# Residual-plus-bias add of the routed low-rank FFN moved from GpSimd to the Vector engine, and the one-off initialisation of the attention stage's operand buffers split between the Vector and Scalar engines

A Trainium2 kernel in raw Bass, reviewed for correctness before it was run.

## The reference

~~~python
import numpy as np
import jax
import jax.numpy as jnp
def _softmax(x, axis=-1):
    return jax.nn.softmax(x, axis=axis)
def _gelu(x):
    return jax.nn.gelu(x, approximate=True)
def _silu(x):
    return jax.nn.silu(x)
def _sigmoid(x):
    return jax.nn.sigmoid(x)
def _layernorm(x, axis=-1, eps=1e-05):
    m = jnp.mean(x, axis=axis, keepdims=True)
    v = jnp.var(x, axis=axis, keepdims=True)
    return (x - m) / jnp.sqrt(v + eps)
def _scatter_add(tgt, idx, src, axis=0):
    return tgt.at[idx].add(src)
def _segment_sum(src, seg, n):
    return jax.ops.segment_sum(src, seg, n)
kernel_name = 'mk_macaron_d2_jaxref_r8_e49966'
def setup_inputs(seed: int=0):
    np.random.seed(seed)
    _w = jnp.asarray
    def _L0_attn_setup():
        import jax, jax.numpy as jnp
        import numpy as np
        import math
        B, T, D = (2, 256, 128)
        N_HEADS = 16
        D_HEAD = D // N_HEADS
        def _rope_tables(t, d_head, dtype=jnp.float32):
            theta = 1.0 / 10000.0 ** (jnp.arange(0, d_head, 2, dtype=jnp.float32) / d_head)
            angles = jnp.outer(jnp.arange(t, dtype=jnp.float32), theta)
            angles = jnp.concatenate([angles, angles], axis=-1)
            return (jnp.cos(angles).astype(dtype), jnp.sin(angles).astype(dtype))
        def _rotate_half(x):
            half = x.shape[-1] // 2
            return jnp.concatenate([-x[..., half:], x[..., :half]], axis=-1)
        def _apply_rope(x, cos, sin):
            return x * cos[None, None] + _rotate_half(x) * sin[None, None]
        key = jax.random.key(seed)
        k1, k2, k3, k4 = jax.random.split(key, 4)
        s_in = 1.0 / math.sqrt(D)
        return {'x': jax.random.normal(k1, (B, T, D), dtype=jnp.float32), 'w_qkv': jax.random.normal(k2, (D, 3 * D), dtype=jnp.float32) * s_in, 'w_out': jax.random.normal(k3, (D, D), dtype=jnp.float32) * s_in, 'b_out': jax.random.normal(k4, (D,), dtype=jnp.float32) * 0.01}
    _L0_attn_in = _L0_attn_setup()
    def _L0_ffn_setup():
        import jax, jax.numpy as jnp
        import numpy as np
        TOP_K = 2
        key = jax.random.key(seed)
        k0, k1, k2, k3, k4 = jax.random.split(key, 5)
        B, S, D, H, E = (4, 256, 128, 256, 8)
        x = jax.random.normal(k0, (B, S, D), dtype=jnp.float32)
        router_w = jax.random.normal(k1, (E, D), dtype=jnp.float32) * D ** (-0.5)
        w_gate = jax.random.normal(k2, (E, D, H), dtype=jnp.float32) * D ** (-0.5)
        w_up = jax.random.normal(k3, (E, D, H), dtype=jnp.float32) * D ** (-0.5)
        w_down = jax.random.normal(k4, (E, H, D), dtype=jnp.float32) * H ** (-0.5)
        return {'x': x, 'router_w': router_w, 'w_gate': w_gate, 'w_up': w_up, 'w_down': w_down}
    _L0_ffn_in = _L0_ffn_setup()
    def _L1_attn_setup():
        import jax, jax.numpy as jnp
        import numpy as np
        import math
        DK = 128
        key = jax.random.key(seed)
        k1, k2 = jax.random.split(key)
        x = jax.random.normal(k1, (4, 256, 128), dtype=jnp.float32)
        W = jax.random.normal(k2, (128, 3 * DK), dtype=jnp.float32) * (1.0 / math.sqrt(128))
        b = jnp.zeros((3 * DK,), dtype=jnp.float32)
        return {'x': x, 'W': W, 'b': b}
    _L1_attn_in = _L1_attn_setup()
    def _L1_ffn_setup():
        import jax, jax.numpy as jnp
        import numpy as np
        D_MODEL, D_FF, RANK = (128, 512, 32)
        B, S = (4, 512)
        key = jax.random.key(seed)
        ks = jax.random.split(key, 7)
        return {'x': jax.random.normal(ks[0], (B, S, D_MODEL), dtype=jnp.float32), 'U1': jax.random.normal(ks[1], (D_MODEL, RANK), dtype=jnp.float32) * 0.02, 'V1': jax.random.normal(ks[2], (RANK, D_FF), dtype=jnp.float32) * 0.02, 'b1': jnp.zeros((D_FF,), dtype=jnp.float32), 'U2': jax.random.normal(ks[3], (D_FF, RANK), dtype=jnp.float32) * 0.02, 'V2': jax.random.normal(ks[4], (RANK, D_MODEL), dtype=jnp.float32) * 0.02, 'b2': jnp.zeros((D_MODEL,), dtype=jnp.float32)}
    _L1_ffn_in = _L1_ffn_setup()
    _d = {'L0_attn_x': _L0_attn_in['x'], 'L0_attn_w_qkv': _L0_attn_in['w_qkv'], 'L0_attn_w_out': _L0_attn_in['w_out'], 'L0_attn_b_out': _L0_attn_in['b_out'], 'L0_ffn_router_w': _L0_ffn_in['router_w'], 'L0_ffn_w_gate': _L0_ffn_in['w_gate'], 'L0_ffn_w_up': _L0_ffn_in['w_up'], 'L0_ffn_w_down': _L0_ffn_in['w_down'], 'L1_attn_W': _L1_attn_in['W'], 'L1_attn_b': _L1_attn_in['b'], 'L1_ffn_U1': _L1_ffn_in['U1'], 'L1_ffn_V1': _L1_ffn_in['V1'], 'L1_ffn_b1': _L1_ffn_in['b1'], 'L1_ffn_U2': _L1_ffn_in['U2'], 'L1_ffn_V2': _L1_ffn_in['V2'], 'L1_ffn_b2': _L1_ffn_in['b2']}
    _x0 = _d['L0_attn_x']
    _d['L0_attn_x'] = jax.random.normal(jax.random.fold_in(jax.random.key(seed), 1), (8, 512, 128), dtype=_x0.dtype)
    del _x0
    return _d
def reference(L0_attn_x, L0_attn_w_qkv, L0_attn_w_out, L0_attn_b_out, L0_ffn_router_w, L0_ffn_w_gate, L0_ffn_w_up, L0_ffn_w_down, L1_attn_W, L1_attn_b, L1_ffn_U1, L1_ffn_V1, L1_ffn_b1, L1_ffn_U2, L1_ffn_V2, L1_ffn_b2):
    def _L0_attn_ref(x, w_qkv, w_out, b_out):
        import jax, jax.numpy as jnp
        import numpy as np
        import math
        B, T, D = (2, 256, 128)
        N_HEADS = 16
        D_HEAD = D // N_HEADS
        def _rope_tables(t, d_head, dtype=jnp.float32):
            theta = 1.0 / 10000.0 ** (jnp.arange(0, d_head, 2, dtype=jnp.float32) / d_head)
            angles = jnp.outer(jnp.arange(t, dtype=jnp.float32), theta)
            angles = jnp.concatenate([angles, angles], axis=-1)
            return (jnp.cos(angles).astype(dtype), jnp.sin(angles).astype(dtype))
        def _rotate_half(x):
            half = x.shape[-1] // 2
            return jnp.concatenate([-x[..., half:], x[..., :half]], axis=-1)
        def _apply_rope(x, cos, sin):
            return x * cos[None, None] + _rotate_half(x) * sin[None, None]
        b, t, d = x.shape
        qkv = x @ w_qkv
        qkv = qkv.reshape(b, t, 3, N_HEADS, D_HEAD)
        q = jnp.transpose(qkv[:, :, 0], (0, 2, 1, 3))
        k = jnp.transpose(qkv[:, :, 1], (0, 2, 1, 3))
        v = jnp.transpose(qkv[:, :, 2], (0, 2, 1, 3))
        cos, sin = _rope_tables(t, D_HEAD, x.dtype)
        q = _apply_rope(q, cos, sin)
        k = _apply_rope(k, cos, sin)
        scores = jnp.einsum('bhqd,bhkd->bhqk', q, k) / math.sqrt(D_HEAD)
        probs = jax.nn.softmax(scores, axis=-1)
        out = jnp.einsum('bhqk,bhkd->bhqd', probs, v)
        out = jnp.transpose(out, (0, 2, 1, 3)).reshape(b, t, d)
        return out @ w_out + b_out
    def _L0_ffn_ref(x, router_w, w_gate, w_up, w_down):
        import jax, jax.numpy as jnp
        import numpy as np
        TOP_K = 2
        B, S, D = x.shape
        E = router_w.shape[0]
        xt = x.reshape(-1, D)
        logits = xt @ router_w.T
        topk_vals, topk_idx = jax.lax.top_k(logits, TOP_K)
        g = jax.nn.sigmoid(topk_vals)
        g = g / (g.sum(axis=-1, keepdims=True) + 1e-10)
        out = jnp.zeros_like(xt)
        for e in range(E):
            ge = jnp.sum(jnp.where(topk_idx == e, g, jnp.zeros_like(g)), axis=-1)
            h = jax.nn.silu(xt @ w_gate[e]) * (xt @ w_up[e])
            out = out + ge[:, None] * (h @ w_down[e])
        return out.reshape(B, S, D)
    def _L1_attn_ref(x, W, b):
        import jax, jax.numpy as jnp
        import numpy as np
        import math
        DK = 128
        qkv = jnp.einsum('btc,cd->btd', x, W) + b
        q, k, v = jnp.split(qkv, 3, axis=-1)
        scale = 1.0 / math.sqrt(DK)
        weights = jnp.einsum('btc,bTc->btT', q, k) * scale
        T = weights.shape[-1]
        mask = jnp.tril(jnp.ones((T, T), dtype=jnp.float32))
        logits = jnp.where(mask == 0, jnp.float32(-9000000000000000.0), weights)
        attention = jax.nn.softmax(logits, axis=-1)
        values = jnp.einsum('btT,bTc->btc', attention, v)
        return values
    def _L1_ffn_ref(x, U1, V1, b1, U2, V2, b2):
        import jax, jax.numpy as jnp
        import numpy as np
        D_MODEL, D_FF, RANK = (128, 512, 32)
        B, S = (4, 512)
        P = jnp.einsum('bsd,dr->bsr', x, U1)
        H = jax.nn.gelu(jnp.einsum('bsr,rf->bsf', P, V1) + b1)
        Q = jnp.einsum('bsf,fr->bsr', H, U2)
        return jnp.einsum('bsr,rd->bsd', Q, V2) + b2
    x = L0_attn_x
    x = x + 0.5 * _L0_ffn_ref(_layernorm(x, axis=-1), L0_ffn_router_w, L0_ffn_w_gate, L0_ffn_w_up, L0_ffn_w_down)
    x = x + _L0_attn_ref(_layernorm(x, axis=-1), L0_attn_w_qkv, L0_attn_w_out, L0_attn_b_out)
    x = x + 0.5 * _L0_ffn_ref(_layernorm(x, axis=-1), L0_ffn_router_w, L0_ffn_w_gate, L0_ffn_w_up, L0_ffn_w_down)
    x = x + 0.5 * _L1_ffn_ref(_layernorm(x, axis=-1), L1_ffn_U1, L1_ffn_V1, L1_ffn_b1, L1_ffn_U2, L1_ffn_V2, L1_ffn_b2)
    x = x + _L1_attn_ref(_layernorm(x, axis=-1), L1_attn_W, L1_attn_b)
    x = x + 0.5 * _L1_ffn_ref(_layernorm(x, axis=-1), L1_ffn_U1, L1_ffn_V1, L1_ffn_b1, L1_ffn_U2, L1_ffn_V2, L1_ffn_b2)
    return x
_drawn_inputs = setup_inputs
def setup_inputs(seed=0):
    import zlib
    import numpy as np
    out = dict(_drawn_inputs(seed))
    spreads = {'L1_attn_b': (0.0, 0.1), 'L1_ffn_b1': (0.0, 0.8), 'L1_ffn_b2': (0.0, 0.1)}
    factors = {'L0_attn_b_out': 2.739,
     'L1_ffn_U1': 8.0,
     'L1_ffn_V1': 8.0,
     'L1_ffn_U2': 8.0,
     'L1_ffn_V2': 8.0}
    for name, (base, spread) in spreads.items():
        noise = np.random.default_rng([zlib.crc32(name.encode()), seed]).standard_normal(out[name].shape)
        drawn = base * np.exp(spread * noise) if base else spread * noise
        out[name] = jnp.asarray(drawn.astype(out[name].dtype))
    for name, factor in factors.items():
        out[name] = (out[name] * factor).astype(out[name].dtype)
    return out
~~~

## The kernel before

This version passed the check below.

Parts that the change does not touch are left out, as marked.

~~~python
from contextlib import ExitStack
import concourse.bass as bass
from concourse import mybir
F32 = mybir.dt.float32
F32R = mybir.dt.float32r
I32 = mybir.dt.int32
U32 = mybir.dt.uint32
ALU = mybir.AluOpType
ACT = mybir.ActivationFunctionType
AX_X = mybir.AxisListType.X
P = 128
B, T, D = 8, 512, 128
NT = T // P
EPS = 1e-5
class Norm:
    def __init__(self, nc, ctx, name, src, const, xt_ps, x=None):
        self.nc, self.src, self.const, self.xt_ps = nc, src, const, xt_ps
        sb = lambda n, s, d=F32: ctx.enter_context(nc.sbuf_tensor(f"{name}_{n}", s, d))
        sem = lambda n: ctx.enter_context(nc.semaphore(f"{name}_{n}"))
        self.x = x or [sb(f"x{k}", [P, NT, D]) for k in range(2)]
        self.xn = [sb(f"xn{k}", [P, NT, D]) for k in range(2)]
        self.stats = [sb(f"stats{k}", [P, NT, 6]) for k in range(2)]
# ... lines 23 to 102 left out
def make_constants(nc, ctx):
    sb = lambda n, s, d=F32: ctx.enter_context(nc.sbuf_tensor(n, s, d))
    const = dict(eps=sb("eps", [P, 8]), minus_half=sb("minus_half", [P, 8]), ident=sb("ident", [P, P]))
    zeroed = ctx.enter_context(nc.semaphore("ident_zeroed"))
# ... lines 107 to 116 left out
R = 32
FF = 512
FC = FF // P
def make_ffn_weights(nc, ctx, U1, V1, b1, U2, V2, b2):
    sb = lambda n, s, d=F32: ctx.enter_context(nc.sbuf_tensor(f"ffn_{n}", s, d))
# ... lines 122 to 125 left out
    loaded = ctx.enter_context(nc.semaphore("ffn_weights_loaded"))
    split = ctx.enter_context(nc.semaphore("ffn_v1_split"))
    def load(pool):
# ... lines 129 to 136 left out
        pool.wait_ge(loaded, 15 * 16)
        nc.gpsimd.tensor_scalar_mul(w["v2_half"][:], w["v2"][:], 0.5).then_inc(split, 1)
        pool.wait_ge(split, 1)
        nc.gpsimd.tensor_scalar_mul(w["b2_half"][:], w["b2"][:], 0.5).then_inc(split, 1)
        pool.wait_ge(split, 2)
        nc.gpsimd.tensor_copy(w["v1_hi"][:], w["v1"][:]).then_inc(split, 1)
        pool.wait_ge(split, 3)
        for g in range(4):
            rows = slice(g * R, (g + 1) * R)
# ... lines 146 to 148 left out
            else:
                last = nc.gpsimd.tensor_copy(w["v1_stack"][rows, :], w["v1"][rows, :])
            last.then_inc(split, 1)
            pool.wait_ge(split, 4 + g)
    return w, load
def ffn_stage(nc, name, src, dst, const, w, routed=None):
    with ExitStack() as ctx:
        sb = lambda n, s, d=F32: ctx.enter_context(nc.sbuf_tensor(f"{name}_{n}", s, d))
        ps = lambda n, s: ctx.enter_context(nc.psum_tensor(f"{name}_{n}", s, F32))
        sem = lambda n: ctx.enter_context(nc.semaphore(f"{name}_{n}"))
# ... lines 159 to 169 left out
        low_ps = ps("low_ps", [P, T])
        out_ps = [ps(f"out_ps{k}", [P, NT, D]) for k in range(2)]
        xt_copied, rank_done, rank_hi, rank_lo = [sem(n) for n in ("xt_copied", "rank_done", "rank_hi", "rank_lo")]
        hid_done, gelu_done, low_done, low_copied = [sem(n) for n in ("hid_done", "gelu_done", "low_done", "low_copied")]
        out_done = sem("out_done")
        xb_done = [sem(f"xb_done{k}") for k in range(2)]
        y_done = [sem(f"y_done{k}") for k in range(2)]
        y_stored = [sem(f"y_stored{k}") for k in range(2)]
        dst_v = dst.rearrange("b (i p) d -> b p i d", p=P)
        with nc.Block() as block:
            @block.sync
            def _(sp):
                def iteration(t):
                    if at := t.after(3):
                        if routed:
                            norm.load(sp, at)
                        else:
                            norm.load(sp, at, xb_done)
                    if at := t.after(0):
                        sp.wait_ge(y_done[at.par], at.pair + 1)
                        sp.dma_start(dst_v[at.u], y[at.par][:]).then_inc(y_stored[at.par], 16)
                skewed(sp, iteration, lead=3)
                for par in range(2):
                    sp.wait_ge(y_stored[par], 16 * (B // 2))
            @block.gpsimd
            def _(pool):
                def iteration(t):
                    if routed and (at := t.after(3)):
                        norm.gather(pool, at)
                    if at := t.after(2):
                        norm.root(pool, at)
                        pool.wait_ge(norm.xn_done[at.par], at.pair + 1)
                        pool.wait_ge(y_done[at.par], at.pair)
                        nc.gpsimd.tensor_tensor(xb[at.par][:], norm.x[at.par][:],
                                                w["b2_half"][:].unsqueeze(1).to_broadcast([P, NT, D]),
                                                ALU.add).then_inc(xb_done[at.par], 1)
                skewed(pool, iteration, lead=3 if routed else 2)
            @block.tensor
            def _(pe):
                def iteration(t):
                    if at := t.after(0):
                        pe.wait_ge(rank_lo, at.u + 1)
                        for c in range(FC):
                            pe.wait_ge(gelu_done, at.u * FC + max(c - 1, 0))
                            nc.tensor.matmul(hid_ps[c % 2][:], w["v1_stack"][:, c * P:(c + 1) * P],
# ... lines 215 to 219 left out
                    if at := t.after(0):
# ... lines 221 to 225 left out
                        pe.wait_ge(low_copied, at.u + 1)
                        pe.wait_ge(y_done[at.par], at.pair)
                        for i in range(NT):
                            last = nc.tensor.matmul(out_ps[at.par][:, i, :], low[at.par][:, i * P:(i + 1) * P],
# ... lines 230 to 235 left out
            def _(act):
                def iteration(t):
# ... lines 238 to 245 left out
                    if at := t.after(1):
                        act.wait_ge(rank_done, at.u + 1)
                        nc.scalar.copy(rank[at.par][:], rank_ps[:]).then_inc(rank_hi, 1)
                    if at := t.after(0):
                        act.wait_ge(low_done, at.u + 1)
                        nc.scalar.copy(low[at.par][:], low_ps[:]).then_inc(low_copied, 1)
                    if at := t.after(2):
                        act.wait_ge(norm.xt_done[at.par], at.pair + 1)
                        nc.scalar.copy(xt[at.par][:], xt_ps[:]).then_inc(xt_copied, 1)
                skewed(act, iteration, lead=2)
            @block.vector
            def _(dve):
                def iteration(t):
# ... lines 259 to 268 left out
                        norm.take(dve, at)
                    if at := t.after(2):
                        norm.normalise(dve, at)
                    if at := t.after(0):
                        dve.wait_ge(out_done, at.u + 1)
                        dve.wait_ge(xb_done[at.par], at.pair + 1)
                        dve.wait_ge(y_stored[at.par], 16 * at.pair)
                        nc.vector.tensor_tensor(y[at.par][:], out_ps[at.par][:], xb[at.par][:],
                                                ALU.add).then_inc(y_done[at.par], 1)
                skewed(dve, iteration, lead=4 if routed else 2)
MASKED = -9000000000000000.0
def make_causal_weights(nc, ctx, W, bias):
    sb = lambda n, s, d=F32: ctx.enter_context(nc.sbuf_tensor(f"causal_{n}", s, d))
    w = dict(w=sb("w", [P, 3 * D]), bias=sb("bias", [P, 3]), bq=sb("bq", [P, 1]), bv=sb("bv", [P, D]),
             mask=sb("mask", [P, P]))
    loaded = ctx.enter_context(nc.semaphore("causal_weights_loaded"))
    made = ctx.enter_context(nc.semaphore("causal_constants_made"))
    def load(pool):
        pool.dma_start(w["w"][:], W).then_inc(loaded, 16)
# ... lines 288 to 299 left out
def causal_stage(nc, name, src, dst, const, w):
    SCALE = float(D) ** -0.5
    with ExitStack() as ctx:
        sb = lambda n, s, d=F32: ctx.enter_context(nc.sbuf_tensor(f"{name}_{n}", s, d))
        ps = lambda n, s: ctx.enter_context(nc.psum_tensor(f"{name}_{n}", s, F32))
        sem = lambda n: ctx.enter_context(nc.semaphore(f"{name}_{n}"))
# ... lines 306 to 332 left out
        with nc.Block() as block:
            @block.sync
            def _(sp):
                def iteration(t):
                    if at := t.after(3):
                        norm.load(sp, at, res_copied)
                    if at := t.after(0):
                        sp.wait_ge(y_done[at.par], at.pair + 1)
                        sp.dma_start(dst_v[at.u], y[at.par][:]).then_inc(y_stored[at.par], 16)
                skewed(sp, iteration, lead=3)
# ... lines 343 to 415 left out
            def _(act):
# ... lines 417 to 423 left out
                def iteration(t):
# ... lines 425 to 440 left out
                    if ahead := t.after(2):
                        act.wait_ge(norm.xt_done[ahead.par], ahead.pair + 1)
                        nc.scalar.copy(xt[ahead.par][:], xt_ps[:]).then_inc(xt_copied, 1)
                skewed(act, iteration, lead=2)
            @block.vector
            def _(dve):
                def row_max(at, i):
                    n = (i + 1) * P
                    dve.wait_ge(score_done, at.u * NT + i + 1)
                    nc.vector.tensor_tensor(score_ps[i % 2][:, i * P:n], score_ps[i % 2][:, i * P:n],
                                            w["mask"][:], ALU.add).then_inc(mask_added, 1)
                    dve.wait_ge(mask_added, at.u * NT + i + 1)
                    nc.vector.tensor_reduce(neg_max[at.par][:, i:i + 1], score_ps[i % 2][:, 0:n], AX_X, ALU.max,
                                            negate=True).then_inc(max_done, 1)
                def iteration(t):
# ... lines 456 to 463 left out
                    if nxt:
                        dve.wait_ge(k_done, nxt.u + 1)
                        nc.vector.tensor_scalar(k_[nxt.par][:], k_ps[:], w["bias"][:, 1:2], None,
                                                ALU.add).then_inc(k_copied, 1)
                    if now:
                        row_max(now, 3)
                    if nxt:
                        dve.wait_ge(v_done, nxt.u + 1)
                        nc.vector.tensor_tensor(v[nxt.par][:], qv_ps[:].rearrange("p (i d) -> p i d", i=NT),
                                                w["bv"][:].unsqueeze(1).to_broadcast([P, NT, D]),
                                                ALU.add).then_inc(v_copied, 1)
                    if ahead:
                        norm.normalise(dve, ahead)
                    if now:
                        dve.wait_ge(exp_done, (now.u + 1) * NT)
                        nc.vector.reciprocal(inv_sum[now.par][:], row_sum[now.par][:]).then_inc(inv_done, 1)
                        dve.wait_ge(inv_done, now.u + 1)
                        dve.wait_ge(value_done, (now.u + 1) * NT)
                        dve.wait_ge(res_copied[now.par], now.pair + 1)
                        dve.wait_ge(y_stored[now.par], 16 * now.pair)
                        for i in range(NT):
                            last = nc.vector.scalar_tensor_tensor(
                                y[now.par][:, i, :], out_ps[:, i, :], inv_sum[now.par][:, i:i + 1],
                                res[now.par][:, i, :], ALU.mult, ALU.add)
                        last.then_inc(y_done[now.par], 1)
                skewed(dve, iteration, lead=2)
H = 16
DH = D // H
SLOTS = H // 2
PARTS = 4
MAX_ROW = PARTS * DH
KROWS = 64
HALF = SLOTS // 2
def make_heads_weights(nc, ctx, wqk, wv, wo, bo, cos, sin):
    sb = lambda n, s, d=F32: ctx.enter_context(nc.sbuf_tensor(f"heads_{n}", s, d))
    w = dict(qk=sb("qk", [P, 2, D]), rot=sb("rot", [P, 2, D]), v=sb("v", [P, D]), o=sb("o", [P, D]),
             bo=sb("bo", [P, D]), cos=sb("cos", [P, T]), sin=sb("sin", [P, T]), k_rest=sb("k_rest", [P, 1]))
    loaded = ctx.enter_context(nc.semaphore("heads_weights_loaded"))
    zeroed = ctx.enter_context(nc.semaphore("heads_k_rest_zeroed"))
    def load(pool):
        pool.dma_start(w["qk"][:], wqk).then_inc(loaded, 16)
        for n in range(2):
            rot = w["rot"][:, n, :].rearrange("p (a e c) -> p a e c", e=2, c=DH // 2 * SLOTS)
            plain = wqk[:, n, :].rearrange("p (a e c) -> p a e c", e=2, c=DH // 2 * SLOTS)
            for e in range(2):
                pool.dma_start(rot[:, :, e, :], plain[:, :, 1 - e, :]).then_inc(loaded, 16)
        pool.dma_start(w["v"][:], wv).then_inc(loaded, 16)
        pool.dma_start(w["o"][:], wo).then_inc(loaded, 16)
        pool.dma_start(w["bo"][:], bo.partition_broadcast(P)).then_inc(loaded, 16)
        pool.dma_start(w["cos"][:], cos).then_inc(loaded, 16)
        pool.dma_start(w["sin"][:], sin).then_inc(loaded, 16)
        nc.gpsimd.memset(w["k_rest"][:], 0.0).then_inc(zeroed, 1)
        for low in range(2):
            row = 64 * low + MAX_ROW
            pool.wait_ge(zeroed, low + 1)
            nc.gpsimd.memset(w["k_rest"][row:row + 1, :], 1.0).then_inc(zeroed, 1)
        pool.wait_ge(loaded, 10 * 16)
    return w, load
class Kept(Norm):
    def __init__(self, nc, ctx, name, const, xt_ps, x, given):
        super().__init__(nc, ctx, name, None, const, xt_ps, x)
        self.given = given
    def wait_for_x(self, dve, at):
        dve.wait_ge(self.given[at.par], at.pair + 1)
def heads_stage(nc, name, src, whole_src, dst, const, w, r, slots, w_route, r_next, slots_next):
    STEPS = H * NT
    SETS = STEPS // 4
    ITEMS = STEPS // 2
    M_B, V, XT, Q, QR, K, KR = 1, 3, 6, 9, 13, 17, 21
    NORM = (26, 29, 32, 35)
    M_A, BACK, PROJECT = 38, 42, 46
    TAKE, STATISTICS, NORMALISE = 1, 49, 58
    ROUTE_STATISTICS, ROUTE_NORMALISE, ROUTE_XT, LOGITS, COUNT, EXPONENT = 48, 53, 56, 60, 24, 5
    with ExitStack() as ctx:
        sb = lambda n, s, d=F32: ctx.enter_context(nc.sbuf_tensor(f"{name}_{n}", s, d))
        ps = lambda n, s: ctx.enter_context(nc.psum_tensor(f"{name}_{n}", s, F32))
        sem = lambda n: ctx.enter_context(nc.semaphore(f"{name}_{n}"))
# ... lines 541 to 554 left out
        inv_sum = sb("inv_sum", [P, NT, H])
        o = [sb(f"o{i}", [P, H, DH]) for i in range(NT)]
        oT = sb("oT", [P, T])
        y = [sb(f"y{k}", [P, NT, D]) for k in range(2)]
        max_ps = [ps(f"max_ps{k}", [P, 2, T]) for k in range(2)]
        score_ps = [ps(f"score_ps{k}", [P, T]) for k in range(2)]
        value_ps = ps("value_ps", [P, T])
        names = ("xt_copied qk_done cos_done sin_done rope_done hi_done lo_done v_done v_copied "
                 "max_done row_max_done m_turned m_negated score_done exp_done value_done ot_copied "
                 "turned inv_done o_done back_done back_copied project_done set_up k_filled")
        (xt_copied, qk_done, cos_done, sin_done, rope_done, hi_done, lo_done, v_done, v_copied,
         max_done, row_max_done, m_turned, m_negated, score_done, exp_done, value_done, ot_copied,
         turned, inv_done, o_done, back_done, back_copied, project_done, set_up, k_filled) = [sem(n) for n in names.split()]
        set_done = [sem(f"set_done{k}") for k in range(2)]
        res_loaded = [sem(f"res_loaded{k}") for k in range(2)]
        res_done = [sem(f"res_done{k}") for k in range(2)]
        y_done = [sem(f"y_done{k}") for k in range(2)]
        y_stored = [sem(f"y_stored{k}") for k in range(2)]
        expanded = [[sem(f"expanded{k}{half}") for half in range(2)] for k in range(2)]
        m_placed = [[sem(f"m_placed{k}{half}") for half in range(2)] for k in range(2)]
        kept = [sem(f"kept{k}") for k in range(2)]
        y_norm = Kept(nc, ctx, f"{name}_y_norm", const, misc_ps, y, y_done)
# ... lines 577 to 583 left out
        spilled = nc.dram_tensor(f"{name}_spilled", [2, 2, 2, 3, DH, SLOTS, T], F32).ap()
        max_spill_done = [sem(f"max_spill_done{half}") for half in range(2)]
        max_spilled = nc.dram_tensor(f"{name}_max_spilled", [2, 2, 2, HALF, NT, P], F32).ap()
        SPILLS, EXPANDS = 5 * 16, 10 * 16
# ... lines 588 to 593 left out
        with nc.Block() as block:
            @block.sync
            def _(sp):
# ... lines 597 to 606 left out
                def spill(at):
                    for n in range(2):
                        sp.wait_ge(lo_done, at.u * 2 + n + 1)
                        for half in range(2):
                            sp.wait_ge(expanded[at.par][half], EXPANDS * at.pair)
                        for part, source in enumerate((hi[n], lo[n], hi[n])[:2 + n]):
                            sp.dma_start(spilled[at.par, n, :, part].rearrange("a d s t -> a (d s) t"),
                                         source[:].bitcast(F32)).then_inc(spill_done[at.par], 16)
                def expand(at, half):
                    if isinstance(at.u, int) and at.u < 2:
                        sp.wait_ge(set_up, at.u + 1)
                    slots = slice(half * HALF, (half + 1) * HALF)
                    for n, wide in ((0, qx), (1, kx)):
                        for par in range(2):
                            for pair in range(2):
                                to = 64 * par + 2 * DH * pair
                                start = pair if n else 0
                                sp.dma_start(wide[at.par][to:to + 2 * DH, slots, :].bitcast(F32),
                                             spilled[at.par, n, par, start:start + 2, :, slots, :]
                                             .rearrange("l d s t -> (l d) s t")).then_inc(expanded[at.par][half], 16)
                    sp.wait_ge(k_filled, 1)
                    for par in range(2):
                        row = 64 * par + MAX_ROW
                        sp.dma_start(qx[at.par][row:row + 1, slots, :].bitcast(F32),
                                     kx[0][MAX_ROW + 1:MAX_ROW + 2, 0:HALF, :].bitcast(F32)).then_inc(expanded[at.par][half], 16)
                def iteration(t):
                    if at := t.after(4):
                        norm.load(sp, at)
                    if at := t.after(0):
                        sp.wait_ge(y_done[at.par], at.pair)
                        sp.wait_ge(kept[at.par], 16 * (at.pair + 1))
                        sp.dma_start(res[at.par][:], src_v[at.u]).then_inc(res_loaded[at.par], 16)
# ... lines 639 to 647 left out
                    if at := t.after(-1):
                        sp.wait_ge(y_done[at.par], at.pair + 1)
                        sp.dma_start(dst_v[at.u], y[at.par][:]).then_inc(y_stored[at.par], 16)
                    if at := t.after(2):
# ... lines 652 to 661 left out
            def _(pool):
                def iteration(t):
                    if at := t.after(0):
                        pool.wait_ge(res_loaded[at.par], 16 * (at.pair + 1))
                        nc.gpsimd.tensor_tensor(res[at.par][:], res[at.par][:],
                                                w["bo"][:].unsqueeze(1).to_broadcast([P, NT, D]),
                                                ALU.add).then_inc(res_done[at.par], 1)
                    if at := t.after(2):
                        for n in range(2):
                            pool.wait_ge(sin_done, at.u * 2 + n + 1)
                            pool.wait_ge(lo_done, at.u * 2 + n)
                            nc.gpsimd.tensor_tensor(rotated[:], by_cos[:], by_sin[:], ALU.add).then_inc(rope_done, 1)
                            pool.wait_ge(hi_done, at.u * 2 + n + 1)
                            nc.gpsimd.tensor_tensor(lo[n][:], rotated[:], hi[n][:].bitcast(F32),
# ... lines 676 to 686 left out
            def _(pe):
# ... lines 688 to 698 left out
                def score(at, k):
                    head, c = 4 * (k // 16) + k % 4, k // 4 % NT
                    places = score_places(at)
                    pe.wait_ge(exp_done, at.u * STEPS + max(k - len(places) + 1, 0))
                    if k % (STEPS // 2) == 0:
                        pe.wait_ge(m_placed[at.par][k // (STEPS // 2)], 32 * (at.pair + 1))
                    nc.tensor.matmul(places[k % len(places)], rows(kx[at.par], head)[:, c * P:(c + 1) * P],
                                     rows(qx[at.par], head), start=True, stop=True).then_inc(score_done, 1)
                def score_for_max(at, n):
                    head = n // 2
                    if n == 0 and isinstance(at.u, int) and at.u < 2:
                        pe.wait_ge(set_up, at.u + 1)
                        pe.wait_ge(k_filled, 4)
                    if n % (ITEMS // 2) == 0:
                        pe.wait_ge(expanded[at.par][n // (ITEMS // 2)], EXPANDS * (at.pair + 1))
                    pe.wait_ge(row_max_done, at.u * ITEMS + max(n - 1, 0))
                    for i in range(2):
                        tile = 2 * (n % 2) + i
                        last = nc.tensor.matmul(
                            max_ps[n % 2][:, i, :], rows(qx[at.par], head)[:, tile * P:(tile + 1) * P],
                            rows(kx[at.par], head), start=True, stop=True)
                    last.then_inc(max_done, 1)
                def turn_max(at, half):
# ... lines 722 to 726 left out
                def iteration(t):
                    past, prev, now, nxt, ahead = [t.after(n) for n in range(-2, 3)]
                    for k in range(STEPS):
# ... lines 730 to 776 left out
                        if prev and k in NORM:
# ... lines 778 to 788 left out
                            for g in range(4):
                                last = nc.tensor.transpose(misc_ps[:, g * P:(g + 1) * P],
                                                           ot[prev.par][g][:, i * P:(i + 1) * P], const["ident"][:])
                            last.then_inc(turned, 1)
                        if nxt and k == M_A:
                            if prev:
                                pe.wait_ge(o_done, (prev.u + 1) * NT)
                            elif ahead:
                                pe.wait_ge(sin_done, (ahead.u + 1) * 2)
                            turn_max(nxt, 0)
                        if prev and k == BACK:
                            if nxt:
                                pe.wait_ge(m_negated, nxt.u * 2 + 1)
                            pe.wait_ge(o_done, (prev.u + 1) * NT)
                            for i in range(NT):
                                last = nc.tensor.transpose(misc_ps[:, i * P:(i + 1) * P],
                                                           o[i][:].rearrange("p h d -> p (h d)"), const["ident"][:])
                            last.then_inc(back_done, 1)
                        if prev and k == PROJECT:
                            pe.wait_ge(back_copied, prev.u + 1)
                            for i in range(NT):
                                last = nc.tensor.matmul(misc_ps[:, i * P:(i + 1) * P], oT[:, i * P:(i + 1) * P],
                                                        w["o"][:], start=True, stop=True)
                            last.then_inc(project_done, 1)
                        if prev and k == ROUTE_XT:
                            y_norm.transpose(pe, prev)
# ... lines 815 to 818 left out
            def _(act):
                def iteration(t):
                    past, prev, now, nxt, ahead = [t.after(n) for n in range(-2, 3)]
                    for k in range(STEPS):
                        if now:
# ... lines 824 to 828 left out
                            nc.scalar.activation(prob[k % 8][:], places[k % len(places)], ACT.Exp,
                                                 scale=float(DH) ** -0.5).then_inc(exp_done, 1)
                        if k % 16 == 3:
                            g = k // 16 - 1
                            at = now if g >= 0 else prev
                            if at:
                                g %= 4
                                act.wait_ge(set_done[1], at.u * (SETS // 2) + 2 * g + 2)
                                if at.after(-2):
                                    act.wait_ge(turned, (at.u - 1) * NT)
                                nc.scalar.copy(ot[at.par][g][:], value_ps[:]).then_inc(ot_copied, 1)
                        if prev and k == BACK + 1:
                            act.wait_ge(back_done, prev.u + 1)
                            nc.scalar.copy(oT[:], misc_ps[:]).then_inc(back_copied, 1)
                        if past and k == EXPONENT:
                            router.exponent(act, past)
                        if prev and k == ROUTE_XT + 1:
                            router.copy_xt(act, prev)
                        if ahead and k == XT + 1:
                            act.wait_ge(norm.xt_done[ahead.par], ahead.pair + 1)
                            if nxt:
                                act.wait_ge(v_done, nxt.u + 1)
                            nc.scalar.copy(xt[:], misc_ps[:]).then_inc(xt_copied, 1)
                        for n, at_step in ((0, QR + 5), (1, KR + 5)):
                            if ahead and k == at_step:
                                act.wait_ge(rope_done, ahead.u * 2 + n + 1)
                                act.wait_ge(spill_done[1 - ahead.par], SPILLS * (ahead.pair + ahead.par))
                                nc.scalar.copy(hi[n][:], rotated[:]).then_inc(hi_done, 1)
                for par in range(2):
                    for low in range(2):
                        row = 64 * low + MAX_ROW
                        nc.scalar.copy(kx[par][row:row + 32, :, :].rearrange("p s t -> p (s t)"),
                                       w["k_rest"][row:row + 32, :].to_broadcast([32, SLOTS * T])).then_inc(k_filled, 1)
                skewed(act, iteration, lead=2, lag=2)
            @block.vector
            def _(dve):
# ... lines 865 to 868 left out
                def iteration(t):
                    past, prev, now, nxt, ahead, normed, fetched = [t.after(n) for n in range(-2, 5)]
                    for k in range(STEPS):
# ... lines 872 to 888 left out
                        for n, at_step in ((0, Q + 1), (1, K + 1)):
                            if ahead and k == at_step:
                                dve.wait_ge(qk_done, ahead.u * 4 + 2 * n + 1)
                                dve.wait_ge(rope_done, ahead.u * 2 + n)
                                nc.vector.tensor_tensor(by_cos[:], misc_ps[:], w["cos"][:], ALU.mult).then_inc(cos_done, 1)
                        for n, at_step in ((0, QR + 1), (1, KR + 1)):
                            if ahead and k == at_step:
                                dve.wait_ge(qk_done, ahead.u * 4 + 2 * n + 2)
                                nc.vector.tensor_tensor(by_sin[:], misc_ps[:], w["sin"][:], ALU.mult).then_inc(sin_done, 1)
                        if prev and k - 1 in NORM:
                            i = NORM.index(k - 1)
                            dve.wait_ge(turned, prev.u * NT + i + 1)
                            wide = misc_ps[:].rearrange("p (h c) -> p h c", c=32)
                            nc.vector.reciprocal(inv_sum[:, i, :], wide[:, :, DH]).then_inc(inv_done, 1)
                            dve.wait_ge(inv_done, prev.u * NT + i + 1)
                            dve.wait_ge(back_done, prev.u)
                            nc.vector.tensor_tensor(o[i][:], wide[:, :, 0:DH],
                                                    inv_sum[:, i, :].unsqueeze(2).to_broadcast([P, H, DH]),
                                                    ALU.mult).then_inc(o_done, 1)
                        if nxt and k == M_A + 1:
                            negate(nxt, 0)
                        if prev and k == PROJECT + 1:
                            dve.wait_ge(project_done, prev.u + 1)
                            dve.wait_ge(y_stored[prev.par], 16 * prev.pair)
                            dve.wait_ge(res_done[prev.par], prev.pair + 1)
                            nc.vector.tensor_tensor(y[prev.par][:], misc_ps[:].rearrange("p (i d) -> p i d", i=NT),
                                                    res[prev.par][:], ALU.add).then_inc(y_done[prev.par], 1)
                        if fetched and k == TAKE:
                            norm.take(dve, fetched)
# ... lines 918 to 923 left out
                        if past and k == COUNT + 1:
                            router.positions(dve, past)
                        if past and k == COUNT + 4:
                            router.gates(dve, past)
                        if normed and k == STATISTICS:
                            norm.combine(dve, normed, kept, 16)
                            norm.statistics(dve, normed)
                        if normed and k == NORMALISE:
                            norm.normalise(dve, normed)
                        if normed and k == NORMALISE + 1 and isinstance(normed.u, int) and normed.u < 2:
                            par = normed.par
                            for low in range(2):
                                row = 64 * low + MAX_ROW
                                nc.vector.memset(qx[par][row:row + 32, :, :].bitcast(F32), 0.0)
                            nc.vector.memset(vx[par][:, :, :, DH + 1:32], 0.0)
                            nc.vector.memset(vx[par][:, :, :, DH:DH + 1], 1.0).then_inc(set_up, 1)
                router.begin(dve)
                skewed(dve, iteration, lead=4, lag=2)
E = 8
HID = 256
BF16 = mybir.dt.bfloat16
REGION = P + B * T
TILES = 2 * B * T // P + E
LOWEST = -3.0e38
X_ROWS = E * REGION
Y_ROWS = TILES * P
def load_experts(nc, ctx, w_gate, w_up, w_down):
    w = dict(plain=ctx.enter_context(nc.sbuf_tensor("experts_plain", [P, E, 2 * HID], F32)),
             down=ctx.enter_context(nc.sbuf_tensor("experts_down", [P, 2 * E, D], F32)),
             loaded=ctx.enter_context(nc.semaphore("experts_loaded")))
# ... lines 954 to 959 left out
def make_route_constants(nc, ctx, router, slots):
    sb = lambda n, s, d=F32: ctx.enter_context(nc.sbuf_tensor(f"route_{n}", s, d))
# ... lines 962 to 964 left out
    loaded = ctx.enter_context(nc.semaphore("router_loaded"))
    filled = ctx.enter_context(nc.semaphore("route_constants_filled"))
    with nc.Block() as block:
        @block.sync
        def _(sp):
            sp.dma_start(w["router"][:], router).then_inc(loaded, 16)
            sp.wait_ge(filled, 1)
            for layer in slots:
                sp.dma_start(layer["x"].rearrange("(e r) d -> r e d", e=E)[0:P],
                             w["zero"][:].unsqueeze(1).to_broadcast([P, E, D])).then_inc(loaded, 16)
            sp.wait_ge(loaded, 3 * 16)
        @block.gpsimd
# ... lines 977 to 987 left out
def make_tables(nc, ctx, name):
    sb = lambda n, s, d=F32: ctx.enter_context(nc.sbuf_tensor(f"{name}_{n}", s, d))
    return dict(sent=sb("sent", [P, B * NT, 2]), at=sb("at", [P, B * NT, 2], U32), gate=sb("gate", [P, B * NT, 2]),
                count=sb("count", [P, E]), expert=sb("expert", [1, TILES], I32), start=sb("start", [1, TILES], I32))
class Router:
    def __init__(self, nc, ctx, name, norm, w, r, slots, logit_ps, ahead_ps, total_ps):
        sb = lambda n, s, d=F32: ctx.enter_context(nc.sbuf_tensor(f"{name}_{n}", s, d))
        sem = lambda n: ctx.enter_context(nc.semaphore(f"{name}_{n}"))
# ... lines 996 to 1030 left out
    def choose(self, dve, at):
        V, top, chosen = self.nc.vector, self.top, self.chosen
        wide = [P, NT, E]
        STEPS = 11
# ... lines 1035 to 1086 left out
    def gates(self, dve, at):
        V = self.nc.vector
# ... lines 1089 to 1110 left out
def route_stage(nc, name, src, const, w, r, slots, load):
    with ExitStack() as ctx:
        ps = lambda n, s: ctx.enter_context(nc.psum_tensor(f"{name}_{n}", s, F32))
# ... lines 1114 to 1163 left out
def finish_routes(nc, ctx, name, w, r, slots, experts, clear):
    sb = lambda n, s, d=F32: ctx.enter_context(nc.sbuf_tensor(f"{name}_{n}", s, d))
    hi, lo = sb("hi", [P, E, 2 * HID], F32R), sb("lo", [P, E, 2 * HID], F32R)
    plain, scattered = experts["plain"], slots["scattered"]
    CHUNKS = 4
    with ExitStack() as inner:
        sb = lambda n, s, d=F32: inner.enter_context(nc.sbuf_tensor(f"{name}_{n}", s, d))
        sem = lambda n: inner.enter_context(nc.semaphore(f"{name}_{n}"))
# ... lines 1172 to 1181 left out
        with nc.Block() as block:
# ... lines 1183 to 1193 left out
            def _(dve):
                V = nc.vector
# ... lines 1196 to 1234 left out
def expert_stage(nc, name, const, w, r, slots, beside):
    WAYS, AHEAD = 8, 6
    with ExitStack() as ctx:
        sb = lambda n, s, d=F32: ctx.enter_context(nc.sbuf_tensor(f"{name}_{n}", s, d))
        ps = lambda n, s: ctx.enter_context(nc.psum_tensor(f"{name}_{n}", s, F32))
        sem = lambda n: ctx.enter_context(nc.semaphore(f"{name}_{n}"))
# ... lines 1241 to 1350 left out
class Combined(Norm):
    def __init__(self, nc, ctx, name, src, const, xt_ps, r, slots):
        super().__init__(nc, ctx, name, src, const, xt_ps)
        sb = lambda n, s, d=F32: ctx.enter_context(nc.sbuf_tensor(f"{name}_{n}", s, d))
        sem = lambda n: ctx.enter_context(nc.semaphore(f"{name}_{n}"))
# ... lines 1356 to 1402 left out
def macaron_kernel(nc, x, w_qk, w_v, w_out, b_out, cos, sin, router, w_gate, w_up, w_down, w_causal, b_causal,
                   u1, v1, b1, u2, v2, b2, out):
    dram = lambda n, s: nc.dram_tensor(n, s, F32).ap()
    between = [dram(f"between{k}", [B, T, D]) for k in range(4)]
    def make_slots(name):
        sem = lambda n: whole.enter_context(nc.semaphore(f"{name}_{n}"))
# ... lines 1409 to 1439 left out
HEADS, D_HEAD = 16, 8
# ... lines 1441 to 1448 left out
def kernel(**inputs):
# ... lines 1450 to 1465 left out
    for name, a in laid.items():
        a = np.ascontiguousarray(a)
        arrays[f"in_{name}_dram"] = a
        args.append(nc.dram_tensor(f"in_{name}_dram", a.shape, mybir.dt.from_np(a.dtype), kind="ExternalInput").ap())
    args.append(nc.dram_tensor("out_0_dram", (B, T, D), F32, kind="ExternalOutput").ap())
# ... lines 1471 to 1474 left out
~~~

## The change

In the FFN stage that combines routed expert outputs, the Pool queue also carries the gathers, so the add of half the output bias to the residual goes to the Vector engine. The unrouted FFN keeps it on GpSimd, through a shared helper `add_bias`. In the attention stage, the constant rows and columns of `qx` and `vx` are set earlier and in smaller pieces. The Vector engine fills `qx[0]` and `vx` during its first two lead trips, and the Scalar engine fills `qx[1]` from a zero column `q_rest`, signalled by a new semaphore `q_filled`.

~~~diff
--- before.py
+++ after.py
@@ -175,8 +175,13 @@
         xb_done = [sem(f"xb_done{k}") for k in range(2)]
         y_done = [sem(f"y_done{k}") for k in range(2)]
         y_stored = [sem(f"y_stored{k}") for k in range(2)]
         dst_v = dst.rearrange("b (i p) d -> b p i d", p=P)
+        def add_bias(engine, ops, at):
+            engine.wait_ge(norm.xn_done[at.par], at.pair + 1)
+            engine.wait_ge(y_done[at.par], at.pair)
+            ops.tensor_tensor(xb[at.par][:], norm.x[at.par][:], w["b2_half"][:].unsqueeze(1).to_broadcast([P, NT, D]),
+                              ALU.add).then_inc(xb_done[at.par], 1)
         with nc.Block() as block:
             @block.sync
             def _(sp):
                 def iteration(t):
@@ -197,13 +202,10 @@
                     if routed and (at := t.after(3)):
                         norm.gather(pool, at)
                     if at := t.after(2):
                         norm.root(pool, at)
-                        pool.wait_ge(norm.xn_done[at.par], at.pair + 1)
-                        pool.wait_ge(y_done[at.par], at.pair)
-                        nc.gpsimd.tensor_tensor(xb[at.par][:], norm.x[at.par][:],
-                                                w["b2_half"][:].unsqueeze(1).to_broadcast([P, NT, D]),
-                                                ALU.add).then_inc(xb_done[at.par], 1)
+                        if not routed:
+                            add_bias(pool, nc.gpsimd, at)
                 skewed(pool, iteration, lead=3 if routed else 2)
             @block.tensor
             def _(pe):
                 def iteration(t):
@@ -274,8 +276,10 @@
                         dve.wait_ge(xb_done[at.par], at.pair + 1)
                         dve.wait_ge(y_stored[at.par], 16 * at.pair)
                         nc.vector.tensor_tensor(y[at.par][:], out_ps[at.par][:], xb[at.par][:],
                                                 ALU.add).then_inc(y_done[at.par], 1)
+                    if routed and (at := t.after(2)):
+                        add_bias(dve, nc.vector, at)
                 skewed(dve, iteration, lead=4 if routed else 2)
 MASKED = -9000000000000000.0
 def make_causal_weights(nc, ctx, W, bias):
     sb = lambda n, s, d=F32: ctx.enter_context(nc.sbuf_tensor(f"causal_{n}", s, d))
@@ -496,9 +500,9 @@
 HALF = SLOTS // 2
 def make_heads_weights(nc, ctx, wqk, wv, wo, bo, cos, sin):
     sb = lambda n, s, d=F32: ctx.enter_context(nc.sbuf_tensor(f"heads_{n}", s, d))
     w = dict(qk=sb("qk", [P, 2, D]), rot=sb("rot", [P, 2, D]), v=sb("v", [P, D]), o=sb("o", [P, D]),
-             bo=sb("bo", [P, D]), cos=sb("cos", [P, T]), sin=sb("sin", [P, T]), k_rest=sb("k_rest", [P, 1]))
+             bo=sb("bo", [P, D]), cos=sb("cos", [P, T]), sin=sb("sin", [P, T]), k_rest=sb("k_rest", [P, 1]), q_rest=sb("q_rest", [P, 1]))
     loaded = ctx.enter_context(nc.semaphore("heads_weights_loaded"))
     zeroed = ctx.enter_context(nc.semaphore("heads_k_rest_zeroed"))
     def load(pool):
         pool.dma_start(w["qk"][:], wqk).then_inc(loaded, 16)
@@ -516,8 +520,11 @@
         for low in range(2):
             row = 64 * low + MAX_ROW
             pool.wait_ge(zeroed, low + 1)
             nc.gpsimd.memset(w["k_rest"][row:row + 1, :], 1.0).then_inc(zeroed, 1)
+        pool.wait_ge(zeroed, 3)
+        nc.gpsimd.memset(w["q_rest"][:], 0.0).then_inc(zeroed, 1)
+        pool.wait_ge(zeroed, 4)
         pool.wait_ge(loaded, 10 * 16)
     return w, load
 class Kept(Norm):
     def __init__(self, nc, ctx, name, const, xt_ps, x, given):
@@ -560,12 +567,12 @@
         score_ps = [ps(f"score_ps{k}", [P, T]) for k in range(2)]
         value_ps = ps("value_ps", [P, T])
         names = ("xt_copied qk_done cos_done sin_done rope_done hi_done lo_done v_done v_copied "
                  "max_done row_max_done m_turned m_negated score_done exp_done value_done ot_copied "
-                 "turned inv_done o_done back_done back_copied project_done set_up k_filled")
+                 "turned inv_done o_done back_done back_copied project_done set_up k_filled q_filled")
         (xt_copied, qk_done, cos_done, sin_done, rope_done, hi_done, lo_done, v_done, v_copied,
          max_done, row_max_done, m_turned, m_negated, score_done, exp_done, value_done, ot_copied,
-         turned, inv_done, o_done, back_done, back_copied, project_done, set_up, k_filled) = [sem(n) for n in names.split()]
+         turned, inv_done, o_done, back_done, back_copied, project_done, set_up, k_filled, q_filled) = [sem(n) for n in names.split()]
         set_done = [sem(f"set_done{k}") for k in range(2)]
         res_loaded = [sem(f"res_loaded{k}") for k in range(2)]
         res_done = [sem(f"res_done{k}") for k in range(2)]
         y_done = [sem(f"y_done{k}") for k in range(2)]
@@ -612,10 +619,12 @@
                         for part, source in enumerate((hi[n], lo[n], hi[n])[:2 + n]):
                             sp.dma_start(spilled[at.par, n, :, part].rearrange("a d s t -> a (d s) t"),
                                          source[:].bitcast(F32)).then_inc(spill_done[at.par], 16)
                 def expand(at, half):
-                    if isinstance(at.u, int) and at.u < 2:
-                        sp.wait_ge(set_up, at.u + 1)
+                    if isinstance(at.u, int) and at.u == 0:
+                        sp.wait_ge(set_up, 1)
+                    if isinstance(at.u, int) and at.u == 1:
+                        sp.wait_ge(q_filled, 2)
                     slots = slice(half * HALF, (half + 1) * HALF)
                     for n, wide in ((0, qx), (1, kx)):
                         for par in range(2):
                             for pair in range(2):
@@ -706,10 +715,11 @@
                                      rows(qx[at.par], head), start=True, stop=True).then_inc(score_done, 1)
                 def score_for_max(at, n):
                     head = n // 2
                     if n == 0 and isinstance(at.u, int) and at.u < 2:
-                        pe.wait_ge(set_up, at.u + 1)
+                        pe.wait_ge(set_up, 2)
                         pe.wait_ge(k_filled, 4)
+                        pe.wait_ge(q_filled, 2 * at.u)
                     if n % (ITEMS // 2) == 0:
                         pe.wait_ge(expanded[at.par][n // (ITEMS // 2)], EXPANDS * (at.pair + 1))
                     pe.wait_ge(row_max_done, at.u * ITEMS + max(n - 1, 0))
                     for i in range(2):
@@ -848,8 +858,14 @@
                             act.wait_ge(norm.xt_done[ahead.par], ahead.pair + 1)
                             if nxt:
                                 act.wait_ge(v_done, nxt.u + 1)
                             nc.scalar.copy(xt[:], misc_ps[:]).then_inc(xt_copied, 1)
+                            if not nxt:
+                                for low in range(2):
+                                    row = 64 * low + MAX_ROW
+                                    nc.scalar.copy(qx[1][row:row + 32, :, :].rearrange("p s t -> p (s t)"),
+                                                   w["q_rest"][row:row + 32, :].to_broadcast([32, SLOTS * T])
+                                                   ).then_inc(q_filled, 1)
                         for n, at_step in ((0, QR + 5), (1, KR + 5)):
                             if ahead and k == at_step:
                                 act.wait_ge(rope_done, ahead.u * 2 + n + 1)
                                 act.wait_ge(spill_done[1 - ahead.par], SPILLS * (ahead.pair + ahead.par))
@@ -929,15 +945,17 @@
                             norm.combine(dve, normed, kept, 16)
                             norm.statistics(dve, normed)
                         if normed and k == NORMALISE:
                             norm.normalise(dve, normed)
-                        if normed and k == NORMALISE + 1 and isinstance(normed.u, int) and normed.u < 2:
-                            par = normed.par
+                        if fetched and not normed and k == TAKE + 1:
                             for low in range(2):
                                 row = 64 * low + MAX_ROW
-                                nc.vector.memset(qx[par][row:row + 32, :, :].bitcast(F32), 0.0)
-                            nc.vector.memset(vx[par][:, :, :, DH + 1:32], 0.0)
-                            nc.vector.memset(vx[par][:, :, :, DH:DH + 1], 1.0).then_inc(set_up, 1)
+                                nc.vector.memset(qx[0][row:row + 32, :, :].bitcast(F32), 0.0)
+                            nc.vector.memset(vx[0][:, :, :, DH + 1:32], 0.0).then_inc(set_up, 1)
+                        if normed and not ahead and k == NORMALISE + 1:
+                            nc.vector.memset(vx[0][:, :, :, DH:DH + 1], 1.0)
+                            nc.vector.memset(vx[1][:, :, :, DH + 1:32], 0.0)
+                            nc.vector.memset(vx[1][:, :, :, DH:DH + 1], 1.0).then_inc(set_up, 1)
                 router.begin(dve)
                 skewed(dve, iteration, lead=4, lag=2)
 E = 8
 HID = 256
~~~

## The check

The check is the build for the chip, then a run in the instruction-level simulator with its race detector on. The run must end, and the outputs must be finite and agree with the reference within bounds. The ways it can end:

A. it passes
B. a data race: two accesses to the same memory (SBUF, PSUM or DRAM) that nothing orders, a PSUM bank conflict among them
C. a semaphore race: a wait that different increments can meet, or an increment or clear that is not ordered with a wait and can change what the wait sees
D. deadlock or hang: instructions wait on each other for ever, whether the build finds the cycle, the simulator stops, or the run times out
E. NaN or inf turns up in an output or on the way
F. wrong values: finite, but they differ from the reference by more than the check allows
G. a read of memory that was never written or still holds another tile's data, or an access out of bounds
H. the build refuses the kernel: no space, an operand or instruction that the hardware rules do not allow, or a check of the builder such as low-precision accumulation
I. the chip stops the program with an error

## The review, before the run

The body of `skewed` is not shown. `t.after(n)` is read here as trip u = t+n, falsy outside 0..7, with t starting at -lead.

**`add_bias` on the Vector engine: self-deadlock.** At trip t the helper handles u = t+2.
- It waits `norm.xn_done[at.par]` for pair+1. `norm.normalise(dve, at)` for the same u stands earlier in the same trip.
- It waits `y_done[at.par]` for pair, which is the y of u-2 = t. That add is the statement just above. The order matters: placed before the y add, the helper would block for ever.
- The y add at trip t needs `xb_done` for u = t, which was produced at trip t-2. The first is u=0 at t=-2, and lead=4 covers it.

**Release of `norm.x`.** The routed load takes no `xb_done`, so the hidden `combine` call presumably waits on it, as the attention stage passes `kept`.
- If combine handles u = t+2 or t+3, it needs the xb of t or t+1, from trip t-2 or t-1. Both are earlier in Vector order.
- Only a combine at `after(4)` would need xb from later in the same trip. `norm.take` belongs at that lead, and the gather is one trip behind it, so this is implausible.

**Pool loses two waits.** The old add also held back the next `norm.gather` and `norm.root`.
- `root(u)` should still follow `statistics(u)`, which follows `normalise(u-2)` and the combine of u-2 on the Vector engine.
- The gather for u+2 follows `root(u)` on Pool, so it also comes after that combine. The attention stage uses the same classes with no `xn_done` or `y_done` wait on Pool.

**`xb` reuse.** The y add reads it and the next `add_bias` overwrites it, behind the `y_done` wait. The operands are fp32 in SBUF, start at partition 0, and use a broadcast already used elsewhere. The arithmetic is the same.

**`set_up` counts.** `fetched and not normed` holds only at t=-4, giving value 1 after the `qx[0]` memsets and the first `vx[0]` memset. `normed and not ahead` holds only at t=-3, giving value 2 after the rest of `vx`.
- SP's first `expand` touches `qx[0]` and waits for 1. It does not touch `vx`.
- PE waits `set_up` for 2 before its first max score, so every later `vx` read follows in PE order.
- Vector's value copies into columns 0:DH are disjoint and come later.
- Leaving earlier memsets to a later memset's increment matches the old code.

**`qx[1]`.** The Scalar engine writes partitions 32–63 and 96–127 at `ahead and not nxt`, which is t=-2 only. `q_filled` reaches 2.
- SP's expand for u=1 waits for 2 before it writes rows 32 and 96.
- PE waits `2 * at.u`: 0 for u=0, which never uses `qx[1]`, and 2 for u=1.
- The Scalar copy depends on the transpose of u=0, which does not depend on `expand` of u=1, so there is no cycle.
- The remaining rows come from `expand`, so no row of either buffer is left unwritten.
- The integer test on u=1 was already relied on by the old `at.u < 2`.

**`q_rest`.** Pool's `zeroed` runs 1, 2, 3, then 4 for the new memset. The final wait for 4 finishes it before the loader returns. The Scalar copy has the same shape and broadcast as the existing `kx` fill.

**Build.** There are 26 names and 26 targets. The cost is one semaphore and four bytes per partition, before any padding. SBUF in this stage looks well filled, so space is a small unknown.

**Least trust.** The `qx[0]` memset now runs at t=-4, before any combine has waited for expert outputs. If the preceding stage left a DMA reading that SBUF, the earlier write could race. The stages shown drain their stores at the end, and the `kx` fill already runs at block start, so this is probably closed. The hidden `combine` call comes second.

Chances: A 88%, B 4%, C 1%, D 3%, E 0.5%, F 1%, G 1%, H 1%, I 0.5%.

Forecast: A

## The result

The version passed the check.

## An earlier try

An earlier version of this change deadlocked:

~~~text
DeadlockException: Deadlock detected!
simulate(): machine quiescent with 17 timeline(s) still parked — deadlock:
  core 0 I-12562: parked on SemWait { wait: SyncWait { sync_type: semaphore, id: 249, ant_name: Some("ffn_a_y_done0"), wait_mode: sem_ge_imm, wait_value: Some(1), wait_reg: None }, receive_overhead_ns: 0 }
  core 0 I-12744: parked on SemWait { wait: SyncWait { sync_type: semaphore, id: 159, ant_name: Some("ffn_a_var_done"), wait_mode: sem_ge_imm, wait_value: Some(4), wait_reg: None }, receive_overhead_ns: 35 }
  core 0 I-12746: parked on DeviceAcquire { device: Engine { engine: Pool, component: WAIT_STAGE }, role: OTHER, parts: DeviceParts { mask: 65535, mode: 0 } }
  core 0 I-12748: parked on DeviceAcquire { device: Engine { engine: Pool, component: WAIT_STAGE }, role: OTHER, parts: DeviceParts { mask: 65535, mode: 0 } }
  core 0 I-12915: parked on DeviceAcquire { device: Engine { engine: PE, component: WAIT_STAGE }, role: OTHER, parts: DeviceParts { mask: 65535, mode: 0 } }
[cut]
~~~

From that version to this one:

~~~diff
--- before.py
+++ after.py
@@ -265,26 +265,26 @@
                     if at := t.after(1):
                         dve.wait_ge(rank_hi, at.u + 1)
                         nc.vector.tensor_tensor(rank[at.par][64:P, :], rank_ps[64:P, :],
                                                 rank[at.par][64:P, :].bitcast(F32),
                                                 ALU.subtract).then_inc(rank_lo, 1)
                     if routed and (at := t.after(4)):
                         norm.take(dve, at)
                     if at := t.after(2):
                         norm.normalise(dve, at)
-                    if routed and (at := t.after(2)):
-                        add_bias(dve, nc.vector, at)
                     if at := t.after(0):
                         dve.wait_ge(out_done, at.u + 1)
                         dve.wait_ge(xb_done[at.par], at.pair + 1)
                         dve.wait_ge(y_stored[at.par], 16 * at.pair)
                         nc.vector.tensor_tensor(y[at.par][:], out_ps[at.par][:], xb[at.par][:],
                                                 ALU.add).then_inc(y_done[at.par], 1)
+                    if routed and (at := t.after(2)):
+                        add_bias(dve, nc.vector, at)
                 skewed(dve, iteration, lead=4 if routed else 2)
 MASKED = -9000000000000000.0
 def make_causal_weights(nc, ctx, W, bias):
     sb = lambda n, s, d=F32: ctx.enter_context(nc.sbuf_tensor(f"causal_{n}", s, d))
     w = dict(w=sb("w", [P, 3 * D]), bias=sb("bias", [P, 3]), bq=sb("bq", [P, 1]), bv=sb("bv", [P, D]),
              mask=sb("mask", [P, P]))
     loaded = ctx.enter_context(nc.semaphore("causal_weights_loaded"))
     made = ctx.enter_context(nc.semaphore("causal_constants_made"))
     def load(pool):
~~~

## Which parts matter

Each of these was run through the same check:

- the change without its part at lines 616 to 712 (from `if isinstance(at.u, int) and at.u < 2:`) of the kernel before: passed the check
- the change without its part at lines 852 to 939 (from `for n, at_step in ((0, QR + 5), (1, KR + 5)):`) of the kernel before: deadlocked ("DeadlockException: Deadlock detected! / simulate(): machine quiescent with 10 timeline(s) still parked — deadlock: /   core 0 I-3357: parked on SemWait { wait: SyncWait { sync_type: semaphore, id: 204, ant_name: Some("heads_q_filled"), wait_mode: sem_ge_imm, wait_value: Some(2), wait_reg: None }, receive_overhead_ns: 0 }")

## Why

**`add_bias` on the Vector engine.** At Vector trip t, the y add handles u = t and the helper handles u = t+2, which has the same parity and is one pair later. The helper's `engine.wait_ge(y_done[at.par], at.pair)` therefore asks for the increment of the y add in the same trip.

In this version that y add stands above the helper, so the increment comes from an instruction already issued. The wait also keeps the helper from overwriting `xb[at.par]` while the y add still reads it. In the other direction, the y add waits `xb_done[at.par]` for pair+1, which the helper supplied two trips earlier.

**The earlier try decides this point.** Between that version and this one, only the order of those two statements differs.
- At t = -2 and t = -1 the helper waits for 0 and passes.
- At t = 0 it handles u = 2, parity 0, pair 1, and waits `y_done[0]` for 1.
- The only supplier of that 1 is the y add of u = 0, which came later in the same Vector trip. The waiter stood first and the holder stood behind it on one in-order queue, so neither could move.

The report prints `ffn_a_y_done0` with `wait_value: Some(1)`. That line alone does not name the engine: SP's store of u = 0 and PE's output matmul for u = 2 wait for the same value. The code order and the one moved statement settle it. The `ffn_a_var_done` wait fits Pool waiting for a Vector result, but the lines behind it are left out.

**The `qx[1]` fill.** Its two Scalar copies write rows 32–63 and 96–127 at t = -2 and are the only increments of `q_filled`. `expand` for u = 1 also writes rows 32 and 96, and PE reads them.

Two runs bound what `q_filled` does.
- With the fills and the new memset block put back to the old form but the waits kept, the program deadlocked on `heads_q_filled` at 2. SP's `sp.wait_ge(q_filled, 2)` and PE's `pe.wait_ge(q_filled, 2 * at.u)` for u = 1 both wait for that value, and nothing supplied it.
- With the waits put back to the old `set_up` form but the fills kept, the check passed.

So the new waits need their producer, but the check does not need the new waits. Other code appears to give the order. The `hi` copies of u = 1 follow the fills on the Scalar queue, `lo` waits `hi_done`, and `spill` of u = 1 waits `lo_done`. That `expand` follows `spill_done` lies in lines left out, so this chain is an inference.

**`set_up` counts.** `fetched and not normed` holds only at t = -4 and gives 1, after the `qx[0]` rows are zeroed. `normed and not ahead` holds only at t = -3 and gives 2, after the rest of `vx`. Of the buffers behind `set_up`, SP's `expand` of u = 0 touches only `qx[0]`, so 1 is the count that matches it. In the passing run with the old waits, PE's wait for u = 0 was back at 1 (for u = 1 it stayed at 2), so something else appears to order the `vx[0]` reads of u = 0 in that run.

**`q_rest`.** Pool's `zeroed` reaches 4 with the new memset, and the loader waits for 4.

**Slip not run.** Without the `if not routed:` guard on Pool, both engines would add and `xb_done` would rise twice per trip. The y add's wait could then be met by the wrong increment.

**Not settled.** No run isolates the `add_bias` move in its final place. The bodies of `norm.combine`, `norm.gather` and `skewed` are left out. That the early `qx[0]` memset is ordered after the preceding stage rests only on the pass. Whether the change saves time is not shown.

## On a chip

The `qx[0]` and `vx` memsets signal only through the last memset of each group, so other engines rely on the earlier ones having landed by then. The Trainium skill's VectorE page says the flush between Vector instructions is not a data-visibility fence, and nothing shown settles this case on a chip. That rests on the code and that page; no chip run is shown.

## The review in hindsight

The forecast was right. The deciding step was placing the helper's wait against its supplier: "That add is the statement just above. The order matters: placed before the y add, the helper would block for ever." The earlier try is that placement, and it deadlocked.

One question was left unasked, though the forecast did not need it. The review rightly counted the `q_filled` waits as ordering the `qx[1]` fill: "SP's expand for u=1 waits for 2 before it writes rows 32 and 96." It did not ask whether the order held without them, and the run with those waits reverted passed. The printed code already suggested it: `spill` has `sp.wait_ge(lo_done, at.u * 2 + n + 1)`, Pool's `lo` waits `hi_done`, and the Scalar `hi` copies of u = 1 come a trip after the fills. The same holds for PE's `set_up` wait for 2 at u = 0: it does put the `vx` reads behind the memsets, but the run with that wait back at 1 passed.

The place named for least trust, the early `qx[0]` memset, raised no report from the race detector. The review left it as probably closed without a line that closes it, and the printed code does not offer one.

## What to carry to other kernels

When work moves onto the queue that also produces what it waits for, check that the increment stands ahead of the wait in program order: a wait whose missing increment stands behind it on the same in-order queue never ends. When a new semaphore is added, check that its increments and its waits arrive together; here, waits without the fills deadlocked on `q_filled`. A wait that looks essential may be covered by a longer chain, so trace that chain before crediting the wait alone with the order; a passing run without the wait is not by itself a reason to drop it.
